# First-layer edge loop on the Vector engine: per-slot message products and a new order of the pipeline stages within a pair

A Trainium2 kernel in raw Bass, reviewed for correctness before it was run.

## The reference

~~~python
import numpy as np
import jax
import jax.numpy as jnp
def _softmax(x, axis=-1):
    return jax.nn.softmax(x, axis=axis)
def _gelu(x):
    return jax.nn.gelu(x, approximate=True)
def _silu(x):
    return jax.nn.silu(x)
def _sigmoid(x):
    return jax.nn.sigmoid(x)
def _layernorm(x, axis=-1, eps=1e-05):
    m = jnp.mean(x, axis=axis, keepdims=True)
    v = jnp.var(x, axis=axis, keepdims=True)
    return (x - m) / jnp.sqrt(v + eps)
def _scatter_add(tgt, idx, src, axis=0):
    return tgt.at[idx].add(src)
def _segment_sum(src, seg, n):
    return jax.ops.segment_sum(src, seg, n)
kernel_name = 'mk_gnn_resnorm_d2_gnn_r16_25a2c8'
def setup_inputs(seed: int=0):
    np.random.seed(seed)
    _w = jnp.asarray
    def _rec_inputs():
        import jax
        import jax.numpy as jnp
        _gk = jax.random.key(seed)
        x = -0.0003713 + 1 * jax.random.normal(jax.random.fold_in(_gk, 1), (3125, 256), jnp.float32)
        _s = jax.random.randint(jax.random.fold_in(_gk, 2), (50000,), 0, 3125, jnp.int32)
        _d = jax.random.randint(jax.random.fold_in(_gk, 3), (50000,), 0, 3125, jnp.int32)
        _loop = jnp.arange(3125, dtype=jnp.int32)
        src = jnp.concatenate([_s, _d, _loop])
        dst = jnp.concatenate([_d, _s, _loop])
        _o = jnp.argsort(dst, stable=True)
        src = src[_o]
        dst = dst[_o]
        return (x, src, dst)
    x, src, dst = _rec_inputs()
    def _L0_gnn_setup():
        import jax, jax.numpy as jnp
        import numpy as np
        import math
        N_NODES = 3125
        N_EDGES = 100000
        C = 256
        H = 8
        HD = C // H
        def _layernorm(x, g, b, eps=1e-05):
            mu = jnp.mean(x, axis=-1, keepdims=True)
            var = jnp.mean(jnp.square(x - mu), axis=-1, keepdims=True)
            return (x - mu) * jax.lax.rsqrt(var + eps) * g + b
        key = jax.random.key(seed)
        ks = jax.random.split(key, 16)
        s = 0.02
        d = {'feat': jax.random.normal(ks[0], (N_NODES, C), jnp.float32), 'edge_src': jax.random.randint(ks[1], (N_EDGES,), 0, N_NODES), 'edge_dst': jax.random.randint(ks[2], (N_EDGES,), 0, N_NODES), 'Wq': jax.random.normal(ks[3], (C, C), jnp.float32) * s, 'bq': jnp.zeros((C,), jnp.float32), 'Wk': jax.random.normal(ks[4], (C, C), jnp.float32) * s, 'bk': jnp.zeros((C,), jnp.float32), 'Wv': jax.random.normal(ks[5], (C, C), jnp.float32) * s, 'bv': jnp.zeros((C,), jnp.float32), 'Wp': jax.random.normal(ks[6], (C, C), jnp.float32) * s, 'bp': jnp.zeros((C,), jnp.float32), 'ln_g': jnp.ones((C,), jnp.float32), 'ln_b': jnp.zeros((C,), jnp.float32), 'W1': jax.random.normal(ks[7], (4 * C, C), jnp.float32) * s, 'b1': jnp.zeros((4 * C,), jnp.float32), 'W2': jax.random.normal(ks[8], (C, 4 * C), jnp.float32) * s, 'b2': jnp.zeros((C,), jnp.float32)}
        return d
    _L0_gnn_all = _L0_gnn_setup()
    _L0_gnn_in = {k: v for k, v in _L0_gnn_all.items() if k in ('Wq', 'bq', 'Wk', 'bk', 'Wv', 'bv', 'Wp', 'bp', 'ln_g', 'ln_b', 'W1', 'b1', 'W2', 'b2')}
    del _L0_gnn_all
    def _L1_gnn_setup():
        import jax, jax.numpy as jnp
        import numpy as np
        N_NODES = 625
        N_EDGES = 20000
        D_IN = 256
        D_OUT = 256
        NEG_SLOPE = 0.2
        key = jax.random.key(seed)
        ks = jax.random.split(key, 8)
        feature = jax.random.normal(ks[0], (N_NODES, D_IN), dtype=jnp.float32)
        src = jax.random.randint(ks[1], (N_EDGES,), 0, N_NODES, dtype=jnp.int32)
        dst = jax.random.randint(ks[2], (N_EDGES,), 0, N_NODES, dtype=jnp.int32)
        s = 1.0 / np.sqrt(D_IN)
        W_s = jax.random.normal(ks[3], (D_OUT, D_IN), dtype=jnp.float32) * s
        W_t = jax.random.normal(ks[4], (D_OUT, D_IN), dtype=jnp.float32) * s
        W_attn = jax.random.normal(ks[5], (1, D_OUT), dtype=jnp.float32) * (1.0 / np.sqrt(D_OUT))
        W_fc = jax.random.normal(ks[6], (D_OUT, D_IN), dtype=jnp.float32) * s
        b_fc = jnp.zeros((D_OUT,), dtype=jnp.float32)
        return {'feature': feature, 'src': src, 'dst': dst, 'W_s': W_s, 'W_t': W_t, 'W_attn': W_attn, 'W_fc': W_fc, 'b_fc': b_fc}
    _L1_gnn_all = _L1_gnn_setup()
    _L1_gnn_in = {k: v for k, v in _L1_gnn_all.items() if k in ('W_s', 'W_t', 'W_attn', 'W_fc', 'b_fc')}
    del _L1_gnn_all
    return {'x': x, 'src': src, 'dst': dst, 'L0_gnn_Wq': _L0_gnn_in['Wq'], 'L0_gnn_bq': _L0_gnn_in['bq'], 'L0_gnn_Wk': _L0_gnn_in['Wk'], 'L0_gnn_bk': _L0_gnn_in['bk'], 'L0_gnn_Wv': _L0_gnn_in['Wv'], 'L0_gnn_bv': _L0_gnn_in['bv'], 'L0_gnn_Wp': _L0_gnn_in['Wp'], 'L0_gnn_bp': _L0_gnn_in['bp'], 'L0_gnn_ln_g': _L0_gnn_in['ln_g'], 'L0_gnn_ln_b': _L0_gnn_in['ln_b'], 'L0_gnn_W1': _L0_gnn_in['W1'], 'L0_gnn_b1': _L0_gnn_in['b1'], 'L0_gnn_W2': _L0_gnn_in['W2'], 'L0_gnn_b2': _L0_gnn_in['b2'], 'L1_gnn_W_s': _L1_gnn_in['W_s'], 'L1_gnn_W_t': _L1_gnn_in['W_t'], 'L1_gnn_W_attn': _L1_gnn_in['W_attn'], 'L1_gnn_W_fc': _L1_gnn_in['W_fc'], 'L1_gnn_b_fc': _L1_gnn_in['b_fc']}
def reference(x, src, dst, L0_gnn_Wq, L0_gnn_bq, L0_gnn_Wk, L0_gnn_bk, L0_gnn_Wv, L0_gnn_bv, L0_gnn_Wp, L0_gnn_bp, L0_gnn_ln_g, L0_gnn_ln_b, L0_gnn_W1, L0_gnn_b1, L0_gnn_W2, L0_gnn_b2, L1_gnn_W_s, L1_gnn_W_t, L1_gnn_W_attn, L1_gnn_W_fc, L1_gnn_b_fc):
    import jax
    import jax.numpy as jnp
    def _L0_gnn_ref(feat, edge_src, edge_dst, Wq, bq, Wk, bk, Wv, bv, Wp, bp, ln_g, ln_b, W1, b1, W2, b2):
        import jax, jax.numpy as jnp
        import numpy as np
        import math
        N_NODES = 3125
        N_EDGES = 100000
        C = 256
        H = 8
        HD = C // H
        def _layernorm(x, g, b, eps=1e-05):
            mu = jnp.mean(x, axis=-1, keepdims=True)
            var = jnp.mean(jnp.square(x - mu), axis=-1, keepdims=True)
            return (x - mu) * jax.lax.rsqrt(var + eps) * g + b
        n = feat.shape[0]
        q = (feat @ Wq.T + bq).reshape(n, H, HD)
        k = (feat @ Wk.T + bk).reshape(n, H, HD)
        v = (feat @ Wv.T + bv).reshape(n, H, HD)
        score = jnp.einsum('ehd,ehd->eh', q[edge_dst], k[edge_src])
        score = jnp.clip(score / math.sqrt(HD), -10.0, 10.0)
        smax = jax.ops.segment_max(score, edge_dst, num_segments=n)
        smax = jnp.where(jnp.isfinite(smax), smax, 0.0)
        ex = jnp.exp(score - smax[edge_dst])
        den = jax.ops.segment_sum(ex, edge_dst, num_segments=n)
        alpha = ex / den[edge_dst]
        wv = jax.ops.segment_sum(alpha[:, :, None] * v[edge_src], edge_dst, num_segments=n).reshape(n, C)
        y = wv @ Wp.T + bp
        x = feat + y
        h = _layernorm(x, ln_g, ln_b)
        h = jax.nn.gelu(h @ W1.T + b1, approximate=False) @ W2.T + b2
        return x + h
    def _L1_gnn_ref(feature, src, dst, W_s, W_t, W_attn, W_fc, b_fc):
        import jax, jax.numpy as jnp
        import numpy as np
        N_NODES = 625
        N_EDGES = 20000
        D_IN = 256
        D_OUT = 256
        NEG_SLOPE = 0.2
        n = feature.shape[0]
        proj_s = feature @ W_s.T
        proj_t = feature @ W_t.T
        z = proj_s[src] + proj_t[dst]
        z = jnp.where(z >= 0, z, NEG_SLOPE * z)
        e = (z @ W_attn.T)[:, 0]
        m = jax.ops.segment_max(e, src, num_segments=n)
        m = jnp.where(jnp.isfinite(m), m, 0.0)
        e_exp = jnp.exp(e - m[src])
        denom = jax.ops.segment_sum(e_exp, src, num_segments=n)
        alpha = e_exp / denom[src]
        msg = feature[src] * alpha[:, None]
        agg = jax.ops.segment_sum(msg, dst, num_segments=n)
        return agg @ W_fc.T + b_fc
    x = _layernorm(x + _L0_gnn_ref(x, src, dst, L0_gnn_Wq, L0_gnn_bq, L0_gnn_Wk, L0_gnn_bk, L0_gnn_Wv, L0_gnn_bv, L0_gnn_Wp, L0_gnn_bp, L0_gnn_ln_g, L0_gnn_ln_b, L0_gnn_W1, L0_gnn_b1, L0_gnn_W2, L0_gnn_b2), axis=-1)
    x = _layernorm(x + _L1_gnn_ref(x, src, dst, L1_gnn_W_s, L1_gnn_W_t, L1_gnn_W_attn, L1_gnn_W_fc, L1_gnn_b_fc), axis=-1)
    return x
_drawn_inputs = setup_inputs
def setup_inputs(seed=0):
    import zlib
    import numpy as np
    out = dict(_drawn_inputs(seed))
    spreads = {'L0_gnn_bq': (0.0, 0.8),
     'L0_gnn_bk': (0.0, 0.8),
     'L0_gnn_bv': (0.0, 0.319),
     'L0_gnn_bp': (0.0, 0.1),
     'L0_gnn_ln_g': (1.0, 0.6),
     'L0_gnn_ln_b': (0.0, 0.8),
     'L0_gnn_b1': (0.0, 0.348),
     'L0_gnn_b2': (0.0, 0.1),
     'L1_gnn_b_fc': (0.0, 0.1)}
    factors = {'L0_gnn_Wq': 8.0, 'L0_gnn_Wk': 8.0, 'L0_gnn_Wv': 5.967}
    for name, (base, spread) in spreads.items():
        noise = np.random.default_rng([zlib.crc32(name.encode()), seed]).standard_normal(out[name].shape)
        drawn = base * np.exp(spread * noise) if base else spread * noise
        out[name] = jnp.asarray(drawn.astype(out[name].dtype))
    for name, factor in factors.items():
        out[name] = (out[name] * factor).astype(out[name].dtype)
    return out
~~~

## The kernel before

This version passed the check below.

Parts that the change does not touch are left out, as marked.

~~~python
from contextlib import ExitStack
import numpy as np
import concourse.bass as bass
from concourse import mybir
ALU = mybir.AluOpType
ACT = mybir.ActivationFunctionType
AX = mybir.AxisListType.X
F32 = mybir.dt.float32
BF16 = mybir.dt.bfloat16
I32 = mybir.dt.int32
I16 = mybir.dt.int16
P = 128
N_NODES = 3125
C = 256
H = 8
HD = C // H
FF = 4 * C
KC = C // P
NF = FF // P
E_DRAWN = 50000
N_EDGES = 2 * E_DRAWN + N_NODES
W = -(-N_NODES // P)
NP = W * P
FAKE = NP - 1
T = -(-N_EDGES // P)
TB = -(-T // P)
TPAD = TB * P
WN = N_NODES // W
G = 30
S = 10
THIRDS = G // S
PAIRS = G // 2
SLOTS = S // 2
FLIGHT = 5
AHEAD = 9
LEAD = 5
RING = 3
R = 2 * RING
HALVES = G // R
LOWS = 4
BLOCKS = -(-T // G)
PARTS = 3
PIECE = G // PARTS
SPAN = 2 * R
LOOKED = THIRDS * SPAN
STREAM = (R, R, R)
VISITS = 678
LOW = 512
CW = C + 2
ROW = CW + C
NB = 5
ROOM = W * 3 * CW // 2
BATCHES = W // NB
SETTLED = -(-(BATCHES - 1) * NB * P // WN)
EARLIEST = -(-NB * P // WN)
EPS = 1e-5
SLOPE = 0.2
CLIP = 10.0 * float(HD) ** 0.5
SCORE_SCALE = 1.0 / float(HD) ** 0.5
FAR = 3.0e38
FAR_NODE = 100000.0
SPREAD = 60.0
assert W % NB == 0 and TPAD >= T + 2 * G and G == THIRDS * S and WN * W == N_NODES and VISITS > W * BLOCKS + 2
def build(nc, io):
    ctx = ExitStack()
    with ctx:
        def sb(name, shape, dt=F32):
            return ctx.enter_context(nc.sbuf_tensor("sb_" + name, shape, dt))
        def psum(name, shape, dt=F32):
            return ctx.enter_context(nc.psum_tensor("ps_" + name, shape, dt))
        def sem(name):
            return ctx.enter_context(nc.semaphore(name))
        def dram(name, shape, dt=F32):
            return nc.dram_tensor(name, shape, dt, kind="Internal").ap()
# ... lines 75 to 205 left out
        hid = stage[:, 0:4, :].rearrange("p (b f) n -> p b (f n)", b=2).rearrange("p b (f n) -> p b f n", n=P)
        def batch_rows(region, at):
            return region[:, at:at + NB * C].rearrange("p (s c) -> p s c", s=NB)
        B = NB * C
# ... lines 210 to 320 left out
        QKV = [
# ... lines 322 to 324 left out
        SMALL = [
# ... lines 326 to 329 left out
        CONSTS = [
# ... lines 331 to 339 left out
        CONST_ALL = 16 * len(CONSTS)
        FIELDS = {"tile": (0, T - 1), "node": (1, N_NODES - WN), "parity": (2, 1)}
# ... lines 342 to 366 left out
        def landed(eng, L, total, v, p):
            eng.wait_ge(gathered[p], (v + total) * 32 + 32 if L else v * 32 + 32)
        def pair(p):
            return slice(2 * (p % FLIGHT), 2 * (p % FLIGHT) + 2)
        def half(h):
            return slice(h * R, (h + 1) * R)
        def later(v, p):
            return (v, p) if p < PAIRS else (v + 1, p - PAIRS)
        def chunk(p):
# ... lines 376 to 382 left out
        STREAMED = [[p for p in range(PAIRS) if streamed(p) and chunk(p) == c] for c in range(THIRDS)]
        GATHERED = [[p for p in range(PAIRS) if not streamed(p) and chunk(p) == c] for c in range(THIRDS)]
        EARLY = (PAIRS + 1) // 2
# ... lines 386 to 393 left out
        NV_ORDER = tiles("st0", 0) + tiles("mv0", 0) + [("rs0", 0)] + tiles("h", 0)
        NA_ORDER = tiles("hT", 0)
        NT_ORDER = tiles("hT", 0)
        NP_ORDER = [(name, it) for it in range(BATCHES) for name in ("xy", "xm", "xr", "xrb")]
# ... lines 398 to 406 left out
        NVS, NAS, NTS, NPS = counted(NV_ORDER), counted(NA_ORDER), counted(NT_ORDER), counted(NP_ORDER)
        NDS = steps(["acc", "shift", "den0", "den1", "den2", "agg"])
        DGS = steps(["shift", "dst", "gathered", "streamed"])
        ND = len(NDS)
        GVS = steps(["agg", "y0", "y1", "st", "mv", "rs", "out"])
        GV = len(GVS)
        GAS = steps(["aggT", "sqrt"])
        GA = len(GAS)
        GTS = steps(["aggT", "y"])
        GT = len(GTS)
        FVS = steps(["iota", "dsum", "den0", "den1", "den2", "recip0", "rest0", "recip1", "rest1", "recip2", "lane", "hi", *(f"feat{i}" for i in range(NB))])
# ... lines 418 to 421 left out
        ZS = steps(["dots", "low", "masked", "kept", "added"])
        DS = steps(["ex", "part0", "left1", "part1", "left2", "part2"])
# ... lines 424 to 455 left out
        GRAPH = [(src_i[:], io["src"]), (dst_i[:], io["dst"]), (dst_rows, io["dst_r"].rearrange("(b p) e -> p b e", p=P)),
                 (src_rows, io["src_r"].rearrange("(b p) e -> p b e", p=P)),
                 (block_rows, io["dst_r"][0:BLOCKS * G, :].rearrange("(k t) e -> k (t e)", t=PIECE))]
        GRAPH_ALL = 16 * len(GRAPH)
        TABLES = {"blocks": 24, "linked": 53, "past": 55, "read": 56}
        @block.sync
        def _(sp):
# ... lines 463 to 479 left out
            def edge_pass(L):
# ... lines 481 to 540 left out
                def run():
                    sp.wait_ge(part_out, all_parts)
                    if L == 0:
                        visit(0)
                        visit(1)
                        with sp.Fori(0, total - 2) as u:
                            visit(sp.snap(u + 2), u)
                        sp.wait_ge(slots_free[0], total * PAIRS + 6)
                        sp.sem_inc(sp_seen, 1)
                        sp.wait_ge(y_stored, most_stored(sp) * 16 + 1)
# ... lines 551 to 554 left out
                        products_out(visit_before(sp))
                        sp.wait_ge(slots_free[0], total * PAIRS + PAIRS)
                        sp.sem_inc(sp_seen, 1)
                        load_inputs(3)
# ... lines 559 to 582 left out
            sp.dma_start(y_rows[N_NODES:NP, :].unsqueeze(0),
                         zeros[:, 0:C].unsqueeze(1).broadcast_to([1, NP - N_NODES, C])).then_inc(y_clear, 16)
            first_parts, first_pass = edge_pass(0)
            first_parts()
# ... lines 587 to 618 left out
            for c in range(THIRDS):
                sp.wait_ge(x_out[c], total * 16 + 1)
                sp.sem_inc(sp_seen, 1)
            sp.wait_ge(slots_free[1], total * PAIRS + PAIRS)
            sp.sem_inc(sp_seen, 1)
            for i in range(NB):
# ... lines 625 to 631 left out
            def indices(tile, c):
                at, n = 2 * GATHERED[c][0], 2 * len(GATHERED[c])
                sp.dma_start(idx[:, at:at + n], io["src"][:, bass.ds(tile + at, n)]).then_inc(idx_in[2][c], 16)
            def features(v):
                node = visit_value(sp, "node", v)
# ... lines 637 to 662 left out
            def visit(v, earlier=None):
                fetch(v + 1)
                after, = value()
                for c in range(THIRDS):
# ... lines 667 to 669 left out
                    if GATHERED[c]:
                        indices(after, c)
                    sp.wait_ge(slots_free[2], v * PAIRS + PAIRS + STREAMED[c][-1] + 1)
                    sp.sem_inc(sp_seen, 1)
                    stream(after, c)
# ... lines 675 to 699 left out
        def _(pool):
# ... lines 701 to 711 left out
            def slot_free(L, v, p):
                pool.wait_ge(slots_free[L], v * PAIRS + p + 1)
                pool.sem_inc(pool_seen, 1)
            def expansions_seen(L, v, p):
# ... lines 716 to 747 left out
            for it in range(BATCHES):
# ... lines 749 to 753 left out
                pool.sem_inc(pool_seen, 1)
                pool.tensor_tensor(batch, batch, bp[:].unsqueeze(1).broadcast_to([P, NB, C]), ALU.add).then_inc(npl, 1)
                pool.wait_ge(npl, NPS["xm", it] + 1)
                pool.sem_inc(pool_seen, 1)
                pool.tensor_tensor(rows, rows, batch, ALU.add).then_inc(npl, 1)
                pool.wait_ge(npl, NPS["xr", it] + 1)
                pool.sem_inc(pool_seen, 1)
                pool.tensor_tensor(rows, rows, b2[:].unsqueeze(1).broadcast_to([P, NB, C]), ALU.add).then_inc(npl, 1)
            pool.wait_ge(proj_stored, 32 * W + 1)
            pool.wait_ge(x1_in, W // NB * 16 + 1)
# ... lines 764 to 777 left out
        def _(pe):
# ... lines 779 to 808 left out
            def expand(L, width, parity, v, p):
# ... lines 810 to 815 left out
                else:
                    pe.wait_ge(slots_free[1], v * PAIRS + p + 1 + PAIRS - RING)
                for i in (0, 1):
                    into = px[:, p % FLIGHT, i * C:i * C + width] if L == 0 else px[:, 2 * (p % RING) + i, 0:width]
                    mm = pe.matmul(into, hots_t[:, 2 * p + i, :], flat(visit_rows[:, bass.ds(parity, 1), 0:width]), start=True, stop=True)
                mm.then_inc(expd[L], 1)
            def sum_pair(v, p, earlier):
                pe.wait_ge(hot[0], v * PAIRS + p + 4)
                pe.wait_ge(slots_free[0], v * PAIRS + p + 1 + PAIRS)
                if p == 0:
                    pe.wait_ge(opened, v + 1)
# ... lines 827 to 847 left out
            fetch, value = visit_registers(pe, "pe0", "parity")
            def visits(v, earlier=None, last=False):
                parity, = value()
                for p in range(PAIRS):
# ... lines 852 to 964 left out
            def sum_rows(v, p):
# ... lines 966 to 971 left out
                for i in (0, 1):
                    mm = pe.matmul(into, weights[:, 2 * p + i, :], x_slots(p)[:, i, :], start=(i == 0 and p % EARLY == 0), stop=True,
                                   skip_group_check=True)
                mm.then_inc(slots_free[2], 1)
            def look(v):
                pe.wait_ge(low_hot, v + 1)
# ... lines 978 to 994 left out
            def sums(v, earlier=None):
                for p in range(PAIRS):
                    if p == 0:
                        pe.wait_ge(early_added, v + 1)
                    if p == EARLY and earlier is not None:
                        pe.wait_ge(gv, earlier * GV + GVS["agg"])
                    sum_rows(v, p)
                    if earlier is not None and p == 3:
                        out_transposed(earlier)
                        agg_carried(v)
                    if earlier is not None and p == 6:
                        out_projected(earlier)
                    if p == 9:
# ... lines 1008 to 1017 left out
        def _(act):
# ... lines 1019 to 1050 left out
            def edge_distances(t0, v, p):
                act.wait_ge(hot[0], v * PAIRS + p + 1)
                act.sem_inc(act_seen, 1)
                for i, j in enumerate(flight(p)):
                    ins = act.activation(away[:, j, :], iota_w[:], ACT.Abs, bias=ndst_f[:, bass.ds(t0 + (2 * p + i), 1)])
                ins.then_inc(far_e, 1)
            def edge_onehots(v, p):
                act.wait_ge(far_e, v * PAIRS + p + 1)
                act.wait_ge(summed, v * PAIRS + p + 1 + FLIGHT - RING)
                act.activation(onehot[:, places(p), :], away[:, places(p), :], ACT.Relu, bias=1.0, scale=-1.0).then_inc(hot[0], 1)
            def exps(v, p):
                act.wait_ge(clp1, v * PAIRS + p + 1)
                act.wait_ge(summed, v * PAIRS + p + 1)
                act.activation(sums_in[:, pair(p), C:C + H], score[:, p % FLIGHT], ACT.Exp, scale=SCORE_SCALE).then_inc(exp1, 1)
            def window_nodes(v, earlier=None):
                if earlier is not None:
                    act.wait_ge(far_e, (earlier + 1) * PAIRS)
                    act.sem_inc(act_seen, 1)
# ... lines 1069 to 1077 left out
            fetch, value = visit_registers(act, "act", "tile")
            def visits(v, earlier=None, last=False):
                t0, = value()
                for p in range(PAIRS):
                    exps(v, p)
                    if not last and p == PAIRS - 1:
                        fetch(v + 1)
                        t0, = value()
                    ahead = p // RING + 4
                    if ahead < HALVES or not last:
                        at, h = (v, ahead) if ahead < HALVES else (v + 1, ahead - HALVES)
                        if p % RING == 0:
                            node_distances(0, at, h)
                        if p % RING == 1:
                            node_onehots(0, at, h)
                    if p + 1 < PAIRS:
                        edge_distances(t0, v, p + 1)
                    elif not last:
                        window_nodes(v + 1, v)
                        edge_distances(t0, v + 1, 0)
                    if p:
                        edge_onehots(v, p - 1)
                    elif earlier is not None:
                        edge_onehots(earlier, PAIRS - 1)
                    if earlier is not None and p == 10:
                        sums_copied(earlier)
                    if earlier is not None and p == PAIRS - 1:
                        product_copied(earlier)
            fetch(0)
# ... lines 1107 to 1117 left out
            act.dma_start(y_rooms[0], y_rows[0:NB * P, :].rearrange("(w p) c -> p w c", p=P)).then_inc(xy_in[0], 16)
            visits(last_visit(act), visit_before(act), last=True)
            edge_onehots(last_visit(act), PAIRS - 1)
            def first_roots(it):
# ... lines 1122 to 1128 left out
            def h_copied(it, s):
                after_pe("hT", it, s)
                for c in range(KC):
                    ins = act.activation(hT[:, s, c, :], tbank[s % 2][:, c * P:(c + 1) * P], ACT.Identity, bias=lnb[:, c:c + 1], scale=lng[:, c:c + 1])
                ins.then_inc(na, 1)
            for s in range(NB):
                h_copied(0, s)
            for it in range(BATCHES):
                more = it + 1 < BATCHES
                for s in range(NB):
# ... lines 1139 to 1141 left out
                    for f in range(NF):
                        ins = act.activation(hid[:, s % 2, f, :], px[:, 2 * (s % 2) + f // 4, (f % 4) * P:(f % 4 + 1) * P], ACT.Gelu, bias=b1[:, f:f + 1])
                    ins.then_inc(na, 1)
                if more:
                    first_roots(it + 1)
# ... lines 1147 to 1186 left out
        def _(dve):
# ... lines 1188 to 1212 left out
            dve.wait_ge(tables, 4)
            lo_b = tile_lo[:].unsqueeze(1).broadcast_to([P, W, TB])
            hi_b = tile_hi[:].unsqueeze(1).broadcast_to([P, W, TB])
            dve.tensor_tensor(hit2[:, 0], lo_b, tcon[:, 1], ALU.is_le).then_inc(tables, 1)
            dve.tensor_tensor(hit2[:, 1], hi_b, tcon[:, 0], ALU.is_ge).then_inc(tables, 1)
            dve.wait_ge(tables, 6)
            dve.tensor_tensor(hit[:], hit2[:, 0], hit2[:, 1], ALU.mult).then_inc(tables, 1)
            dve.wait_ge(tables, 7)
            dve.tensor_tensor(hit2[:], hit[:].unsqueeze(1).broadcast_to([P, 2, W, TB]), tcon[:, 2:4], ALU.mult).then_inc(tables, 1)
            dve.wait_ge(tables, 8)
            dve.tensor_reduce(span[:], hit2[:], AX, ALU.max).then_inc(tables, 1)
# ... lines 1224 to 1240 left out
            n = 20
            def link(ins):
                nonlocal n
                n += 1
                ins.then_inc(tables, 1)
                dve.wait_ge(tables, n)
            qkv_rows(2, 3)
# ... lines 1248 to 1281 left out
            link(dve.tensor_copy(vtot[:, 0:1], wf[:, 4, 1:2]))
            link(dve.tensor_tensor(vtot[:, 1:5], wf[:, 4, 1:2].broadcast_to([1, 4]), before_end[:], ALU.subtract))
            link(dve.tensor_scalar(wf[:, 3], wf[:, 1], -float(G), None, ALU.mult))
            link(dve.tensor_tensor(wf[:, 3], wf[:, 3], wf[:, 0], ALU.subtract))
# ... lines 1286 to 1300 left out
            link(dve.tensor_scalar(past[0:1, :], past[0:1, :], wf[:, 0, 0:1], float(T - 1), ALU.add, ALU.min))
            link(dve.tensor_scalar(past[0:1, :], past[0:1, :], by_block[0:1, 1:2], None, ALU.mult))
            link(dve.tensor_scalar(excess[0:1, 0:BLOCKS], visit[0:1, 0:BLOCKS], by_block[0:1, 0:1], float(G), ALU.mult, ALU.mult))
            link(dve.tensor_tensor(past[0:1, 0:BLOCKS], past[0:1, 0:BLOCKS], excess[0:1, 0:BLOCKS], ALU.add))
            dve.tensor_copy(vtab[:, VISITS:2 * VISITS], n_tab[0:1, :])
            dve.tensor_scalar(nn_tab[:], n_tab[:], -1.0, lanes[:, 1:2], ALU.mult, ALU.add)
            link(dve.tensor_copy(vtab[:, 0:VISITS], past[0:1, :]))
            dve.sem_inc(vtab_done, 1)
            qkv_rows(7, 8)
            dve.tensor_copy(short_early, dst_rows).then_inc(short_set, 1)
            dve.tensor_scalar(src_rows, src_rows, P - 1, None, ALU.bitwise_and).then_inc(lo_set, 1)
            dve.wait_ge(lo_set, 1)
            dve.tensor_copy(lo_early, src_rows).then_inc(lo_set, 1)
            qkv_rows(8, W)
            dve.wait_ge(qkv_out, 2 * W + 1)
            dve.sem_inc(dve_seen, 1)
            dve.wait_ge(part_out, BATCHES * 16 + 1)
            dve.scalar_tensor_tensor(out=moved[:, 1:VISITS], in0=n_tab[:, 0:VISITS - 1], scalar=lanes[:, 0:1], in1=n_tab[:, 1:VISITS],
                                     op0=ALU.add, op1=ALU.subtract).then_inc(moved_set, 1)
            dve.wait_ge(moved_set, 1)
            dve.sem_inc(q_ready, 1)
            total = visit_count(dve)
            dve.sem_inc(summed, FLIGHT)
            dve.sem_inc(opened, 1)
            dve.sem_inc(mul1, FLIGHT)
            dve.sem_inc(slots_free[0], PAIRS)
            dve.sem_inc(slots_free[1], PAIRS)
            dve.sem_inc(expd[0], PAIRS)
            dve.sem_inc(wp_act, 1)
            dve.sem_inc(expd[1], PAIRS)
            dve.sem_inc(dpe, HALVES)
            dve.sem_inc(proj_stored, 1)
            dve.sem_inc(y_stored, 1)
            def products(v, p):
                dve.wait_ge(expd[0], v * PAIRS + p + 1 + PAIRS)
                landed(dve, 0, total, v, p)
                dve.tensor_tensor(prod[:, p % 3].rearrange("p (j c) -> p j c", j=2), px[:, p % FLIGHT, :].rearrange("p (j c) -> p j c", j=2),
                                  kv_pairs[p][:, :, 0:C], ALU.mult).then_inc(mul1, 1)
            def scores(v, p):
                dve.wait_ge(mul1, v * PAIRS + p + 1 + FLIGHT)
                dve.tensor_reduce(score[:, p % FLIGHT], prod[:, p % 3].rearrange("p (j h d) -> p j h d", j=2, h=H), AX, ALU.add).then_inc(red1, 1)
            def clipped(v, p):
                dve.wait_ge(red1, v * PAIRS + p + 1)
                dve.scalar_tensor_tensor(out=score[:, p % FLIGHT], in0=score[:, p % FLIGHT], scalar=CLIP,
                                         in1=floor[:].rearrange("p (j h) -> p j h", j=2), op0=ALU.min, op1=ALU.max).then_inc(clp1, 1)
            def messages(v, p):
                dve.wait_ge(exp1, v * PAIRS + p + 1)
                dve.tensor_tensor(sums_in[:, pair(p), 0:C].rearrange("p j (h d) -> p j h d", h=H),
                                  kv_pairs[p][:, :, C:2 * C].rearrange("p j (h d) -> p j h d", h=H),
                                  sums_in[:, pair(p), C:C + H].unsqueeze(3).broadcast_to([P, 2, H, HD]),
                                  ALU.mult).then_inc(slots_free[0], 1)
            def sums_kept(v):
                dve.wait_ge(summed, v * PAIRS + EARLY + FLIGHT)
                dve.tensor_copy(agg[:], pa[:, 0:C + H]).then_inc(opened, 1)
            def finish(v, step):
                if step == "acc":
                    dve.wait_ge(opened, v + 2)
                    dve.wait_ge(summed, v * PAIRS + PAIRS + FLIGHT)
                    dve.tensor_tensor(agg[:], agg[:], px[:, FLIGHT, 0:C + H], ALU.add).then_inc(nd, 1)
                    dve.tensor_scalar(shift_hot[:], iota[:], moved[:, bass.ds(v + 1, 1)], None, ALU.is_equal).then_inc(nd, 1)
                if step == "den0":
                    dve.wait_ge(nd, v * ND + NDS["acc"])
                    dve.tensor_scalar(den[:, 0], agg[:, C:C + H], 0.0, None, ALU.is_equal).then_inc(nd, 1)
                if step == "den1":
                    dve.wait_ge(nd, v * ND + NDS["den0"])
                    dve.tensor_tensor(den[:, 1], den[:, 0], agg[:, C:C + H], ALU.add).then_inc(nd, 1)
                if step == "den2":
                    dve.wait_ge(nd, v * ND + NDS["den1"])
                    dve.reciprocal(den[:, 2], den[:, 1]).then_inc(nd, 1)
                if step == "agg":
                    dve.wait_ge(nd, v * ND + NDS["den2"])
                    dve.tensor_tensor(normed.rearrange("p (h d) -> p h d", h=H), agg[:, 0:C].rearrange("p (h d) -> p h d", h=H),
                                      den[:, 2].unsqueeze(2).broadcast_to([P, H, HD]), ALU.mult).then_inc(nd, 1)
            FINISH = ["acc", "den0", "den1", "den2", "agg"]
            def visits(v, earlier=None, last=False):
                for p in range(PAIRS):
                    if earlier is not None and 1 <= p <= len(FINISH):
                        finish(earlier, FINISH[p - 1])
                    if p + 3 < PAIRS or not last:
                        clipped(*later(v, p + 3))
                    if p + 6 < PAIRS or not last:
                        products(*later(v, p + 6))
                    if p + 4 < PAIRS or not last:
                        scores(*later(v, p + 4))
                    messages(v, p)
                    if p == EARLY + 2:
                        sums_kept(v)
            for p in range(6):
                if p >= 3:
                    clipped(0, p - 3)
                products(0, p)
                if p >= 2:
                    scores(0, p - 2)
            visits(0)
            with dve.Fori(0, total - 2) as u:
                visits(dve.snap(u + 1), u)
            visits(last_visit(dve), visit_before(dve), last=True)
            dve.sem_inc(nv, 1)
            dve.sem_inc(ndot, 1)
            dve.sem_inc(x1_in, 1)
            def first_statistics(it):
                dve.wait_ge(npl, NPS["xm", it] + 1)
                for s in range(NB):
                    dve.bn_stats(stats0[:, s], y_rooms[it][:, s]).then_inc(nv, 1)
                for s in range(NB):
                    dve.wait_ge(nv, NVS["st0", it, s] + 1)
                    dve.sem_inc(dve_seen, 1)
                    dve.bn_aggr(mv0[:, s], stats0[:, s]).then_inc(nv, 1)
            def first_norm(it):
                dve.wait_ge(na0, it + 1)
                dve.reciprocal(rstd0[:, 1, :], rstd0[:, 0, :]).then_inc(nv, 1)
                dve.wait_ge(nv, NVS["rs0", it] + 1)
                for s in range(NB):
                    dve.tensor_scalar(h0[:, s], y_rooms[it][:, s], mv0[:, s, 0:1], rstd0[:, 1, s:s + 1], ALU.subtract, ALU.mult).then_inc(nv, 1)
            finish(last_visit(dve), "acc")
            first_statistics(0)
            for step in FINISH[1:]:
                finish(last_visit(dve), step)
            first_norm(0)
            def sums_out_of(it, s):
                dve.wait_ge(nt, NTS["mlp", it, s])
                dve.tensor_tensor(xs[:, s], px[:, 4 + s % 2, 0:C], x_rooms[it][:, s], ALU.add).then_inc(nv, 1)
            for it in range(BATCHES):
                more = it + 1 < BATCHES
                if more:
                    first_statistics(it + 1)
                dve.wait_ge(npl, NPS["xrb", it] + 1)
                for s in range(3):
                    sums_out_of(it, s)
                if more:
# ... lines 1431 to 1463 left out
            dve.wait_ge(part_out, 2 * (W // NB) * 16 + 1)
            dve.tensor_copy(low_iota, iota_b[:].unsqueeze(2).broadcast_to([P, P, G]))
            dve.tensor_copy(iota_j, iota_b[:, 0:W].unsqueeze(2).broadcast_to([P, W, G])).then_inc(fv, 1)
            dve.wait_ge(fv, FVS["iota"])
            def weighed(v, step):
                def done(name):
                    dve.wait_ge(dsplit, v * len(DS) + DS[name])
                if step == "high":
                    t0 = visit_value(dve, "tile", v)
                    dve.tensor_tensor(hi_hot, iota_j, src_hib[:, bass.ds(t0, G)].unsqueeze(1).broadcast_to([P, W, G]), ALU.is_equal).then_inc(dh, 1)
                if step == "ex":
                    dve.wait_ge(den_ex, v + 1)
# ... lines 1476 to 1484 left out
                if step.startswith("low"):
# ... lines 1486 to 1488 left out
                    dve.tensor_tensor(lo_hot[:, some], low_iota[:, some],
                                      src_lob[:, bass.ds(t0, G)].unsqueeze(1).broadcast_to([P, P // LOWS, G]), ALU.is_equal)
                if step in ("spread0", "spread1", "spread2"):
                    a = int(step[-1])
                    done(f"part{a}")
                    dve.wait_ge(dh, v + 1)
                    ins = dve.tensor_tensor(hi_ex[:, a], hi_hot, ex_parts[:, a].unsqueeze(1).broadcast_to([P, W, G]), ALU.mult)
                    if a == 2:
                        ins.then_inc(dv, 1)
            WEIGHED = {0: ["low0"], 1: ["low1"], 2: ["high"], 3: ["ex", "low2"], 4: ["part0"], 5: ["spread0", "left1"], 6: ["part1", "low3"],
                       7: ["left2", "spread1"], 8: ["part2"], 9: ["spread2"]}
            def scored(v, earlier=None, second=False):
                t0 = visit_value(dve, "tile", v)
                attn_high = attn_hi[:] if earlier is None or second else attn_bank
                def rows(p):
                    dve.wait_ge(expd[1], v * PAIRS + p + 1 + PAIRS)
                    landed(dve, 1, total, v, p)
                    dve.tensor_tensor(zbuf[:, pair(p), 0:C], px[:, places(p), 0:C], proj_slots(p)[:, :, 0:C], ALU.add)
                    dve.tensor_tensor(low_dots[:, :, 2 * p:2 * p + 2].rearrange("p c j -> p j c"), px[:, places(p), C:CW],
                                      proj_slots(p)[:, :, C:CW], ALU.add).then_inc(slots_free[1], 1)
                def attend(p):
                    dve.wait_ge(slots_free[1], v * PAIRS + p + 1 + PAIRS)
                    for i in (0, 1):
                        ins = dve.scalar_tensor_tensor(out=prod[:, p % 3, i * C:i * C + C], in0=zbuf[:, 2 * (p % FLIGHT) + i, 0:C], scalar=0.0, in1=attn_high,
                                                       op0=ALU.max, op1=ALU.mult, accum_out=dots[:, 0, 2 * p + i:2 * p + i + 1])
                    if p == PAIRS - 1:
                        ins.then_inc(zs, 1)
                rows(0)
                for p in range(PAIRS):
# ... lines 1518 to 1523 left out
                    if second and p == 2:
                        dve.wait_ge(shift_pe, 2)
                        dve.tensor_scalar(shift[:], pa[:, P:P + 1], -1.0, None, ALU.mult).then_inc(shift_set, 1)
                    if earlier is not None:
                        for step in WEIGHED.get(p, []):
                            weighed(earlier, step)
                def at(name):
                    return v * len(ZS) + ZS[name]
                dve.wait_ge(zs, at("dots"))
                dve.tensor_tensor(dots[:, 1], dots[:, 0], low_dots[:, 0], ALU.add).then_inc(zs, 1)
                dve.wait_ge(zs, at("low"))
                dve.tensor_tensor(dots[:, 2], dots[:, 1], low_dots[:, 1], ALU.mult).then_inc(zs, 1)
                dve.tensor_copy(kept, low_dots[:, 1]).then_inc(zs, 1)
                dve.wait_ge(zs, at("kept"))
                if earlier is None:
                    dve.tensor_reduce(top[:, 0:1], dots[:, 2], AX, ALU.max).then_inc(shift_set, 1)
                some = e_all[:, bass.ds(t0, G)]
                dve.tensor_tensor(some, some, dots[:, 2], ALU.add).then_inc(zs, 1)
                dve.wait_ge(zs, at("added"))
                dve.sem_inc(dve_seen, 1)
            scored(0)
# ... lines 1545 to 1550 left out
            for c in range(THIRDS):
                dve.wait_ge(x_out[c], total * 16 + 1)
                dve.sem_inc(dve_seen, 1)
            last = last_visit(dve)
            for step in ("low0", "low1", "low2", "low3", "high", "ex", "part0", "spread0", "left1", "part1", "spread1", "left2", "part2", "spread2"):
                weighed(last, step)
            dve.memset(e_all[:, T:TPAD], -FAR).then_inc(sv, 1)
            dve.tensor_reduce(rng[:, 0:1], e_all[:, 0:T], AX, ALU.max).then_inc(ev, 1)
# ... lines 1559 to 1575 left out
            with dve.If_ne(slow, 0):
# ... lines 1577 to 1617 left out
                by_lane = node_max_all.rearrange("p (w n) -> p w n", n=P)
                dve.tensor_tensor(by_lane, by_lane, ident[:].unsqueeze(1).broadcast_to([P, W, P]), ALU.mult).then_inc(sv, 1)
                dve.wait_ge(sv, NP * 11 + 9)
                dve.tensor_reduce(dsum[:], by_lane, AX, ALU.add).then_inc(sv, 1)
# ... lines 1622 to 1637 left out
            dve.tensor_copy(lane, lanes[:, 0:1]).then_inc(fv, 1)
            dve.tensor_copy(hi_iota, iota_b[:, 0:W].unsqueeze(1).broadcast_to([P, 3, W])).then_inc(fv, 1)
            dve.wait_ge(fv, FVS["hi"])
            dve.wait_ge(ea, 1)
# ... lines 1642 to 1644 left out
            def high_onehots(v):
                t0 = dve.value_load(vtab[0:1, bass.ds(v, 1)], min_val=0, max_val=T - 1)
                high = src_hib[:, bass.ds(t0, LOOKED)].rearrange("p (c j) -> p c j", c=THIRDS)[:, :, 0:R]
                for c in range(THIRDS):
                    ins = dve.tensor_tensor(hi_g[:, c].rearrange("p (j n) -> p j n", j=R),
                                            hi_iota.rearrange("p a w -> p (a w)").unsqueeze(1).broadcast_to([P, R, 3 * W]),
                                            high[:, c].unsqueeze(2).broadcast_to([P, R, 3 * W]), ALU.is_equal)
                ins.then_inc(hi_set, 1)
            def reciprocals(v):
                dve.wait_ge(hi_set, v + 1)
# ... lines 1655 to 1660 left out
            dve.sem_inc(out_stored, 1)
            dve.sem_inc(slots_free[2], PAIRS)
            dve.memset(agg[:], 0.0).then_inc(acc_clear, 1)
            dve.wait_ge(acc_clear, 1)
            def output(v):
                def at(name):
                    return v * GV + GVS[name]
                dve.wait_ge(gt, v * GT + GTS["y"])
                dve.tensor_tensor(sums_out, pn[:, C:2 * C], bfc[:], ALU.add).then_inc(gv, 1)
                dve.wait_ge(gv, at("y0"))
                dve.sem_inc(dve_seen, 1)
                dve.wait_ge(x1_row_in, v * 16 + 16)
                dve.tensor_tensor(sums_out, sums_out, x1_rows, ALU.add).then_inc(gv, 1)
                dve.wait_ge(gv, at("y1"))
                dve.bn_stats(stats[:, 0], sums_out).then_inc(gv, 1)
                dve.wait_ge(gv, at("st"))
                dve.sem_inc(dve_seen, 1)
                dve.bn_aggr(mv[:, 0], stats[:, 0]).then_inc(gv, 1)
                dve.wait_ge(ga, v * GA + GAS["sqrt"])
                dve.reciprocal(rstd[:, 1, 0:1], rstd[:, 0, 0:1]).then_inc(gv, 1)
                dve.wait_ge(gv, at("rs"))
                dve.sem_inc(dve_seen, 1)
                dve.wait_ge(out_stored, v * 16 + 1)
                dve.tensor_scalar(out_stage, sums_out, mv[:, 0, 0:1], rstd[:, 1, 0:1], ALU.subtract, ALU.mult).then_inc(gv, 1)
            def sums(v, earlier=None):
# ... lines 1686 to 1694 left out
                def weighted(pairs):
                    for p in pairs:
                        for j in (2 * p, 2 * p + 1):
                            ins = dve.tensor_scalar(weights[:, j, :], iota_n[:], dst_g[:, j:j + 1], ex_g[:, j:j + 1], ALU.is_equal, ALU.mult)
                        ins.then_inc(hot[1], 1)
                weighted(range(EARLY))
                if earlier is not None:
                    late_added(earlier)
                weighted(range(EARLY, PAIRS))
                low_onehots(v + 1)
                high_onehots(v + 1)
                if earlier is not None:
                    output(earlier)
                reciprocals(v + 1)
                dve.wait_ge(slots_free[2], v * PAIRS + EARLY + PAIRS)
                dve.tensor_copy(agg[:, 0:C], pa[:, 0:C]).then_inc(early_added, 1)
            def late_added(v):
                dve.wait_ge(early_added, v + 2)
                dve.wait_ge(slots_free[2], (v + 1) * PAIRS + PAIRS)
                dve.tensor_tensor(agg[:, 0:C], agg[:, 0:C], late, ALU.add).then_inc(gv, 1)
            low_onehots(0)
            high_onehots(0)
            for i in range(NB):
                some = slice(i * W // NB, (i + 1) * W // NB)
                dve.wait_ge(x1_back[i], 16)
                dve.tensor_tensor(feats[:, some, :], x1[:, some, :], denom[:, 2, some].unsqueeze(2).broadcast_to([P, W // NB, C]), ALU.mult).then_inc(fv, 1)
            reciprocals(0)
            sums(0)
# ... lines 1723 to 1727 left out
INPUTS = ["src", "dst", "dst_r", "src_r", "x", "xt", "wqkv", "bqkv", "wp", "bp", "lng", "lnb", "w1", "b1", "w2", "b2",
          "wst", "attn", "wfc", "bfc", "c_iota", "c_ident", "c_iotan", "c_lanes", "c_tcon", "c_visit", "c_parity"]
def shape_constants():
# ... lines 1731 to 1739 left out
    return {
        "c_iota": np.broadcast_to(np.arange(P, dtype=np.float32), (P, P)).copy(),
        "c_ident": np.eye(P, dtype=np.float32),
        "c_iotan": np.broadcast_to(np.where(lane < WN, lane, FAR_NODE), (P, P)).astype(np.float32),
        "c_lanes": np.stack([lane, np.where(lane < WN, -lane, -FAR_NODE)], axis=1).astype(np.float32),
        "c_parity": np.arange(VISITS, dtype=np.int32)[None, :] % 2,
        "c_tcon": grid,
        "c_visit": np.broadcast_to(np.arange(VISITS, dtype=np.float32), (W, VISITS)).copy(),
    }
def kernel(x, src, dst, L0_gnn_Wq, L0_gnn_bq, L0_gnn_Wk, L0_gnn_bk, L0_gnn_Wv, L0_gnn_bv, L0_gnn_Wp, L0_gnn_bp,
# ... lines 1750 to 1752 left out
    from concourse.bass_utils import run_bass_kernel_spmd
    a = {k: np.asarray(v) for k, v in locals().items() if k not in ("bacc", "run_bass_kernel_spmd")}
    x = np.zeros((NP, C), a["x"].dtype)
    x[:N_NODES] = a["x"]
# ... lines 1757 to 1776 left out
    io = {k: nc.dram_tensor(f"in_{k}", arrays[f"in_{k}"].shape, mybir.dt.from_np(arrays[f"in_{k}"].dtype), kind="ExternalInput").ap()
          for k in INPUTS}
    io["out"] = nc.dram_tensor("out", (N_NODES, C), F32, kind="ExternalOutput").ap()
# ... lines 1780 to 1782 left out
~~~

## The change

The Vector engine's trip in the first attention pass is rearranged so that fewer instructions wait for the result of the one just before them. The message product of a pair is split into one instruction per slot. The trip then runs the products six pairs ahead, the first message half, the clip three pairs ahead, the scores four pairs ahead, and the second message half. The pair is released once, by the second half, so the counts other engines wait on stay the same.

~~~diff
--- before.py
+++ after.py
@@ -1342,14 +1342,17 @@
             def clipped(v, p):
                 dve.wait_ge(red1, v * PAIRS + p + 1)
                 dve.scalar_tensor_tensor(out=score[:, p % FLIGHT], in0=score[:, p % FLIGHT], scalar=CLIP,
                                          in1=floor[:].rearrange("p (j h) -> p j h", j=2), op0=ALU.min, op1=ALU.max).then_inc(clp1, 1)
-            def messages(v, p):
-                dve.wait_ge(exp1, v * PAIRS + p + 1)
-                dve.tensor_tensor(sums_in[:, pair(p), 0:C].rearrange("p j (h d) -> p j h d", h=H),
-                                  kv_pairs[p][:, :, C:2 * C].rearrange("p j (h d) -> p j h d", h=H),
-                                  sums_in[:, pair(p), C:C + H].unsqueeze(3).broadcast_to([P, 2, H, HD]),
-                                  ALU.mult).then_inc(slots_free[0], 1)
+            def messages(v, p, i):
+                if i == 0:
+                    dve.wait_ge(exp1, v * PAIRS + p + 1)
+                at = 2 * (p % FLIGHT) + i
+                ins = dve.tensor_tensor(sums_in[:, at, 0:C].rearrange("p (h d) -> p h d", h=H),
+                                        kv_pairs[p][:, i, C:2 * C].rearrange("p (h d) -> p h d", h=H),
+                                        sums_in[:, at, C:C + H].unsqueeze(2).broadcast_to([P, H, HD]), ALU.mult)
+                if i:
+                    ins.then_inc(slots_free[0], 1)
             def sums_kept(v):
                 dve.wait_ge(summed, v * PAIRS + EARLY + FLIGHT)
                 dve.tensor_copy(agg[:], pa[:, 0:C + H]).then_inc(opened, 1)
             def finish(v, step):
@@ -1375,15 +1378,16 @@
             def visits(v, earlier=None, last=False):
                 for p in range(PAIRS):
                     if earlier is not None and 1 <= p <= len(FINISH):
                         finish(earlier, FINISH[p - 1])
+                    if p + 6 < PAIRS or not last:
+                        products(*later(v, p + 6))
+                    messages(v, p, 0)
                     if p + 3 < PAIRS or not last:
                         clipped(*later(v, p + 3))
-                    if p + 6 < PAIRS or not last:
-                        products(*later(v, p + 6))
                     if p + 4 < PAIRS or not last:
                         scores(*later(v, p + 4))
-                    messages(v, p)
+                    messages(v, p, 1)
                     if p == EARLY + 2:
                         sums_kept(v)
             for p in range(6):
                 if p >= 3:
~~~

## The check

The check is the build for the chip, then a run in the instruction-level simulator with its race detector on. The run must end, and the outputs must be finite and agree with the reference within bounds. The ways it can end:

A. it passes
B. a data race: two accesses to the same memory (SBUF, PSUM or DRAM) that nothing orders, a PSUM bank conflict among them
C. a semaphore race: a wait that different increments can meet, or an increment or clear that is not ordered with a wait and can change what the wait sees
D. deadlock or hang: instructions wait on each other for ever, whether the build finds the cycle, the simulator stops, or the run times out
E. NaN or inf turns up in an output or on the way
F. wrong values: finite, but they differ from the reference by more than the check allows
G. a read of memory that was never written or still holds another tile's data, or an access out of bounds
H. the build refuses the kernel: no space, an operand or instruction that the hardware rules do not allow, or a check of the builder such as low-precision accumulation
I. the chip stops the program with an error

## The review, before the run

**Split message product.** Slot `at = 2 * (p % FLIGHT) + i` covers the same two slots as `pair(p)`. The operand views are `[P, H, HD]` and the broadcast uses `unsqueeze(2)`, so shapes and values match the old form.
- The wait on `exp1` is taken at `i == 0` and still stands for `i == 1`, later in the same queue.
- Only the second half increments `slots_free[0]`. That is one per pair, as before, so `sum_pair`'s `v * PAIRS + p + 1 + PAIRS` and the sync engine's `total * PAIRS + PAIRS` still fit.
- Releasing on the last of several in-order instructions is what `rows` already does with `slots_free[1]`.

**sums_in.** `exps` waits `summed >= v * PAIRS + p + 1`. With the initial FLIGHT of 5, this means the sum of pair p-5 is done. Both message halves come after `exp1`. Safe.

**score, five slots.** `scores(p+4)` rewrites the slot last used by pair p-1. `exps(p-1)` has finished, because `messages(p-1, 0)` waited on its `exp1`. Safe.

**px banks.** The product's waits on `expd[0]` and `landed` are unchanged, and `mul1` counts are the same. `agg`, `opened`, `nd` and `finish` keep their places. Safe.

**Deadlock.** `messages(p, 0)` needs `exps(p)`. That needs `clipped(p)`, issued three trips earlier, and the sum of pair p-5. Nothing issued later in the trip is required. Safe.

**prod, three slots.** This is the doubtful place. `products(p+6)` writes `prod[:, (p+6) % 3]`, which is slot `p % 3`. Its last reader is `scores(p+3)`, issued in trip p-1, on slot `(p+3) % 3`, also `p % 3`.

In the old trip `clipped(p+3)` stood between them. Its `dve.wait_ge(red1, v * PAIRS + p + 1)`, evaluated for pair p+3, waits until exactly that `scores` has completed. The wait served the clip's read of `score`, and it also ordered the reuse of `prod`. The new trip issues `products(p+6)` first, so the wait comes after the overwrite.

Concrete case: the prologue ends at p = 5 with `clipped(0, 2)`, `products(0, 5)`, `scores(0, 3)`. The next data instruction, at trip 0 of `visits(0)`, is `products(0, 6)`. `scores(0, 3)` reads `prod[:, 0]` and `products(0, 6)` writes `prod[:, 0]`.

Other waits that might order the two:
- `expd[0]` for pair 6 comes from PE. Its px bank reuse needs only the product of pair 1.
- `gathered[6]` says that the gathered rows landed, and does not cover `scores(0, 3)`.
- `mul1`, waited on inside `scores(3)`, covers product 3 and not the reduction's read.
- No sum on PE can be required before this expansion. `products(6)` precedes `messages(0, 0)`, so such a chain would already have hung.

In later trips only `messages(p-1, 1)` lies between, and it has no wait.

What remains is Vector queue order. The Trainium skill's VectorE page says an instruction that is not held may start before the previous one has emptied, and that the drain is not a visibility fence. That page measures read-after-write, so whether the detector also objects to write-after-read needs evidence from this kernel.

The kernel supplies it on the Scalar engine. `edge_distances` waits on `hot[0]`, which `edge_onehots` on the same engine increments, before rewriting the three-slot `away`. `window_nodes` waits on the engine's own `far_e` before starting the next window. Both are same-engine reuse waits with no other visible purpose. The prologue also keeps `clipped(0, p - 3)` ahead of `products(0, p)`, for the same slot reuse.

Values would probably come out right in a simulator that executes the queue in order, so the race detector would object before any comparison.

**Least trust:** `products(*later(v, p + 6))` ahead of `clipped(*later(v, p + 3))`, on `prod[:, p % 3]`.

A 0.14, B 0.79, C 0.01, D 0.02, E 0.005, F 0.015, G 0.005, H 0.01, I 0.005

Forecast: B

## The result

The version failed with a data race.

~~~text
RaceCondition: Single-core race (core 0)
WRITE(sb_prod) without proper synchronization with prior op READ(sb_prod) which is DVE instruction #142, but this WRITE is only synchronized with DVE instructions through #139.
Prior Instruction I-7268 : DVE TensorReduce wait:S[mul1]>=9 out=[dt.float32@sb_score_set+48:[[80, 128], [1, 16]]] in=[dt.float32@sb_prod_set:[[1536, 128], [32, 16], [1, 32]]] op=AluOpType.add axis=AxisListType.X  update:S[red1]++1
Current Instruction I-7271 : DVE TensorTensor wait:S[gathered6]>=32 out=[dt.float32@sb_prod_set:[[1536, 128], [1, 512]]] in=[dt.float32@ps_px_set+512:[[3072, 128], [1, 512]], dt.float32@sb_slots_set:[[3096, 128], [512, 2], [1, 256]]] op=AluOpType.mult  update:S[mul1]++1
~~~

## The repair

A later version passed the same check. Against the failing version:

~~~diff
--- before.py
+++ after.py
@@ -1315,38 +1315,41 @@
             dve.wait_ge(qkv_out, 2 * W + 1)
             dve.sem_inc(dve_seen, 1)
             dve.wait_ge(part_out, BATCHES * 16 + 1)
             dve.scalar_tensor_tensor(out=moved[:, 1:VISITS], in0=n_tab[:, 0:VISITS - 1], scalar=lanes[:, 0:1], in1=n_tab[:, 1:VISITS],
                                      op0=ALU.add, op1=ALU.subtract).then_inc(moved_set, 1)
             dve.wait_ge(moved_set, 1)
             dve.sem_inc(q_ready, 1)
             total = visit_count(dve)
             dve.sem_inc(summed, FLIGHT)
+            dve.sem_inc(red1, RING)
             dve.sem_inc(opened, 1)
             dve.sem_inc(mul1, FLIGHT)
             dve.sem_inc(slots_free[0], PAIRS)
             dve.sem_inc(slots_free[1], PAIRS)
             dve.sem_inc(expd[0], PAIRS)
             dve.sem_inc(wp_act, 1)
             dve.sem_inc(expd[1], PAIRS)
             dve.sem_inc(dpe, HALVES)
             dve.sem_inc(proj_stored, 1)
             dve.sem_inc(y_stored, 1)
             def products(v, p):
+                dve.wait_ge(red1, v * PAIRS + p + 1)
+                dve.sem_inc(dve_seen, 1)
                 dve.wait_ge(expd[0], v * PAIRS + p + 1 + PAIRS)
                 landed(dve, 0, total, v, p)
                 dve.tensor_tensor(prod[:, p % 3].rearrange("p (j c) -> p j c", j=2), px[:, p % FLIGHT, :].rearrange("p (j c) -> p j c", j=2),
                                   kv_pairs[p][:, :, 0:C], ALU.mult).then_inc(mul1, 1)
             def scores(v, p):
                 dve.wait_ge(mul1, v * PAIRS + p + 1 + FLIGHT)
                 dve.tensor_reduce(score[:, p % FLIGHT], prod[:, p % 3].rearrange("p (j h d) -> p j h d", j=2, h=H), AX, ALU.add).then_inc(red1, 1)
             def clipped(v, p):
-                dve.wait_ge(red1, v * PAIRS + p + 1)
+                dve.wait_ge(red1, v * PAIRS + p + 1 + RING)
                 dve.scalar_tensor_tensor(out=score[:, p % FLIGHT], in0=score[:, p % FLIGHT], scalar=CLIP,
                                          in1=floor[:].rearrange("p (j h) -> p j h", j=2), op0=ALU.min, op1=ALU.max).then_inc(clp1, 1)
             def messages(v, p, i):
                 if i == 0:
                     dve.wait_ge(exp1, v * PAIRS + p + 1)
                 at = 2 * (p % FLIGHT) + i
                 ins = dve.tensor_tensor(sums_in[:, at, 0:C].rearrange("p (h d) -> p h d", h=H),
                                         kv_pairs[p][:, i, C:2 * C].rearrange("p (h d) -> p h d", h=H),
                                         sums_in[:, at, C:C + H].unsqueeze(2).broadcast_to([P, H, HD]), ALU.mult)
~~~

## Which parts matter

Each of these was run through the same check:

- only the part of the repair at lines 1324 to 1324 (from `dve.sem_inc(opened, 1)`) of the failing version: failed with a data race ("RaceCondition: Single-core race (core 0) / READ(sb_score) without proper synchronization with prior op WRITE(sb_score) which is DVE instruction #133, but this READ is only synchronized with DVE instructions through #130. / Prior Instruction I-7248 : DVE TensorReduce wait:S[mul1]>=6 out=[dt.float32@sb_score_set:[[80, 128], [1, 16]]] in=[dt.float32@sb_prod_set:[[1536, 128], [32, 16], [1, 32]]] op=AluOpType.add axis=AxisListType.X  update:S[red1]++1")
- only the part of the repair at lines 1335 to 1335 (from `dve.wait_ge(expd[0], v * PAIRS + p + 1 + PAIRS)`) of the failing version: deadlocked ("DeadlockException: Deadlock detected! / simulate(): machine quiescent with 13 timeline(s) still parked — deadlock: /   core 0 I-1857: parked on SemWait { wait: SyncWait { sync_type: semaphore, id: 184, ant_name: Some("expd0"), wait_mode: sem_ge_reg, wait_value: None, wait_reg: Some("Pool_tmp_1854") }, receive_overhead_ns: 8 }")
- only the part of the repair at lines 1343 to 1343 (from `dve.wait_ge(red1, v * PAIRS + p + 1)`) of the failing version: deadlocked ("DeadlockException: Deadlock detected! / simulate(): machine quiescent with 14 timeline(s) still parked — deadlock: /   core 0 I-1893: parked on SemWait { wait: SyncWait { sync_type: semaphore, id: 184, ant_name: Some("expd0"), wait_mode: sem_ge_reg, wait_value: None, wait_reg: Some("Pool_tmp_1890") }, receive_overhead_ns: 8 }")
- the repair without its part at lines 1324 to 1324 (from `dve.sem_inc(opened, 1)`) of the failing version: deadlocked ("DeadlockException: Deadlock detected! / simulate(): machine quiescent with 13 timeline(s) still parked — deadlock: /   core 0 I-1857: parked on SemWait { wait: SyncWait { sync_type: semaphore, id: 184, ant_name: Some("expd0"), wait_mode: sem_ge_reg, wait_value: None, wait_reg: Some("Pool_tmp_1854") }, receive_overhead_ns: 8 }")
- the repair without its part at lines 1335 to 1335 (from `dve.wait_ge(expd[0], v * PAIRS + p + 1 + PAIRS)`) of the failing version: failed with a data race, as before
- the repair without its part at lines 1343 to 1343 (from `dve.wait_ge(red1, v * PAIRS + p + 1)`) of the failing version: failed with a data race ("RaceCondition: Single-core race (core 0) / READ(sb_score) without proper synchronization with prior op WRITE(sb_score) which is DVE instruction #133, but this READ is only synchronized with DVE instructions through #130. / Prior Instruction I-7254 : DVE TensorReduce wait:S[mul1]>=6 out=[dt.float32@sb_score_set:[[80, 128], [1, 16]]] in=[dt.float32@sb_prod_set:[[1536, 128], [32, 16], [1, 32]]] op=AluOpType.add axis=AxisListType.X  update:S[red1]++1")

## Why

The fault is the new order in `visits`. `products(*later(v, p + 6))` now stands ahead of `clipped(*later(v, p + 3))`, whose wait on `red1` had guarded the slot of `prod` that this product rewrites.

`products(v, p)` writes `prod[:, p % 3]`, so pair p+6 reuses the slot of pair p+3. The last reader of that slot is `scores` for pair p+3, issued in trip p-1. In the version before, `clipped` for pair p+3 came ahead of that write in trip p. Its `dve.wait_ge(red1, v * PAIRS + p + 1)` held the queue until exactly that `scores` had completed. The wait served the clip's read of `score`, and it also ordered the reuse of `prod`. After the swap it comes behind the overwrite.

The message fits the first trip of `visits(0)`.
- The prior instruction waits `mul1 >= 9`. From `v * PAIRS + p + 1 + FLIGHT` with v = 0, p is 3. It writes `score` at offset 48, which is slot 3, so it is `scores(0, 3)`.
- The current instruction waits `gathered6 >= 32` and reads `px` at offset 512, slot 6 % 5 = 1. It is `products(0, 6)`.
- Both use `prod` at offset 0, slot 0.

The numbers agree as well. The prologue ends with `scores(0, 2)`, `clipped(0, 2)`, `products(0, 5)`, `scores(0, 3)`. If the last is #142, then `scores(0, 2)` is #139. `clipped(0, 2)` waited for that one, and the tool reports order "only" through #139.

The repair has three parts that work together. The cure is `dve.wait_ge(red1, v * PAIRS + p + 1)` inside `products`, with `dve.sem_inc(red1, RING)` as its seed. For pair 6 it asks for 7. Less the seed of 3, that is four reductions, pairs 0 to 3, the last of which is the reader. The write now waits for the reader's completion, so this is a real order and not a silenced check.

The runs of parts bear this out.
- With the seed and the shift but without the wait in `products`, the race is as before.
- With the wait but no seed, the run deadlocks. In code order `products(0, 0)` comes first and wants `red1 >= 1`. `scores(0, 0)`, which would raise it, stands later in the same queue, so the waiter blocks its own holder.
- With only the clip's `+ RING`, `clipped(0, 0)` wants 4. At that point only `scores(0, 0)` stands ahead of it, and `scores(0, 1)` to `scores(0, 3)` come later in the queue. It deadlocks too.
- With the seed but the clip's wait unshifted, `red1 >= 1` is met by the seed. The clip's read of `score` slot 0 then races with `scores(0, 0)`. Two runs show this race, at #133.

So the seed and the shift do not order `prod` themselves. The seed lets the first three products start, and the shift keeps the clip's old meaning.

The split of `messages`, with its single release of `slots_free[0]`, has nothing to do with the fault: `messages` does not touch `prod`, and its wait on `exp1` is kept. The repaired version keeps the split and passes.

Some points stay open. `dve.sem_inc(dve_seen, 1)` was only run together with its wait, so its own need is not shown. The deadlock lines print one parked instruction, waiting on `expd0` with a Pool register. The Vector engine's parked wait is inferred from the code. Putting `clipped` back ahead of `products` while keeping the split messages was not run.

## On a chip

This is not settled by anything shown: the Trainium skill's VectorE page measures stale data for a read after a write on the same engine with no semaphore, and gives no measurement for a write that follows a read. That page also says the next instruction may start before the previous one has drained, so the page does not guarantee the order; the failing version's run stopped at the race without a comparison of values, and no run shown used a chip.

## The review in hindsight

The review was right, and named the pair of instructions that the tool later printed: "`scores(0, 3)` reads `prod[:, 0]` and `products(0, 6)` writes `prod[:, 0]`."

The deciding step was to ask what the moved `clipped` had been ordering besides its own read: "The wait served the clip's read of `score`, and it also ordered the reuse of `prod`." It then closed the alternatives one by one (`expd[0]`, `gathered[6]`, `mul1`) instead of trusting queue order.

One sentence is inexact: "In later trips only `messages(p-1, 1)` lies between, and it has no wait." When `earlier` is given, `finish(earlier, FINISH[p - 1])` opens trips 1 to 5, and `sums_kept(v)` closes trip EARLY + 2. Both contain waits. They concern `opened`, `nd` and `summed`, and the counts they wait for are reached without the `scores` of the previous trip or anything the Vector engine issues behind it, so the conclusion holds. The first trip, where the tool stopped, has none of them.

Its remark that the values would probably come out right was not tested by any run.

## What to carry to other kernels

When instructions of one engine are reordered, list for each moved wait every buffer whose reuse it was ordering, not only the operand it was written for. In this check, program order on the Vector engine did not count as order for a write over a slot that an earlier instruction still reads; a wait or an explicit drain that covers the reader's completion was required. When a new wait for index + 1 makes a semaphore gate slot reuse, check that the semaphore is seeded with the number of free slots and that every existing wait on it is shifted by the same amount: leaving out the seed deadlocked here, and leaving out the shift produced another race.
